# A change to a kernel

A Trainium2 kernel in Tile. Each change is traced through the code before it is run; then its result is given, and at the end why.

## The kernel

This version passes the check below. Parts that the changes do not touch are left out, as marked.

~~~python
import math
from contextlib import ExitStack
import numpy as np
import concourse.bass as bass
import concourse.tile as tile
from concourse import mybir
from concourse._compat import with_exitstack
F16 = mybir.dt.float16
F32 = mybir.dt.float32
I32 = mybir.dt.int32
AF = mybir.ActivationFunctionType
ALU = mybir.AluOpType
AX = mybir.AxisListType
PSUM = bass.MemoryType.PSUM
DRAM = bass.MemoryType.DRAM
P = 128
L = 2048
H = 512
NB = 8
NS = 64
NJ = L // P
G = 32
NG = H // G
GB = G * NB
HS = 16
EPS = 1e-5
SC = 32.0
SW = 64.0
LEV = 7
TCKW = dict(schedule_with_timeline_sim=True)
KT = H // P
JF = 4
QC = 4
BP = 2 * P
NQB = NJ // QC
FA11, FA12, FN22, FS1, FS2, FS3, FS4 = range(7)
FB11, FB22, FB21, FT1, FT3, FT2, FT4 = range(7)
UX, UY, UV, UZ = range(4)
FIRST = (((FA11, FB11, UX), (FS2, FT2, UY)), ((FS1, FT1, UV), (FS3, FT3, UZ)))
THEN = ((FA12, FB21, UX), (FN22, FT4, UZ), (FS4, FB22, UV))
ND1 = 3
ND = (2, 2, 3, 3, 3, 3) + (5,) * 10
QRE, QIM, B1, B2, P1, P2, LRE, LIM, STEP, DD = range(10)
@with_exitstack
def s4_gated_block(ctx, tc, a, dbg=None):
    nc = tc.nc
    V, S, T, Q = nc.vector, nc.scalar, nc.tensor, nc.gpsimd
    dma = nc.sync.dma_start
    const = ctx.enter_context(tc.tile_pool(name="const", bufs=1))
    dram = ctx.enter_context(tc.tile_pool(name="dram", bufs=1, space=DRAM))
    kpad = dram.tile([2, H // HS, 2 * P, HS], F16, name="kpad")
    y_d = dram.tile([NJ, P, H // HS, NB, HS], F32, name="y_d")
    x1_d = dram.tile([NJ, P, NB, H], F32, name="x1_d")
    z_d = dram.tile([NJ, P, NB, H], F32, name="z_d")
    u_d = dram.tile([NJ, P, H], F32, name="u_d")
    wf_d = dram.tile([7, P, 2, 7, 2, BP], F16, name="wf_d")
    uo_d = dram.tile([KT, P, 2, H], F16, name="uo_d")
    cst = const.tile([P, 2 * P + 3 * NJ + 2], F32, name="cst")
    dma(out=cst, in_=a["consts"])
# ... lines 60 to 67 left out
    kp = kctx.enter_context(tc.tile_pool(name="kp", bufs=1))
    pcol = kp.tile([P, 10], F32, name="pcol")
    dma(out=pcol, in_=a["pcol"])
    def col(i):
        return pcol[:, i : i + 1]
    at16 = kp.tile([P, 2, P], F16, name="at16")
    bm16 = kp.tile([P, 2, P], F16, name="bm16")
    aps = kp.tile([P, LEV + 1, 2, P], F16, name="aps")
    ch16 = kp.tile([P, 2, H], F16, name="ch16")
    unsc = const.tile([P, 1], F32, name="unsc")
    def split(hi, lo, src):
        S.activation(hi, src, AF.Copy)
        V.tensor_tensor(lo, src, hi, ALU.subtract)
    nhalf = const.tile([P, NB], F32, name="nhalf")
    V.memset(nhalf, -0.5)
    mu1 = kp.tile([P, NJ, NB], F32, name="mu1")
    rs1 = kp.tile([P, NJ, NB], F32, name="rs1")
    cb = kctx.enter_context(tc.tile_pool(name="cb", bufs=2))
    ectx, mctx, rctx, pctx = ExitStack(), ExitStack(), ExitStack(), ExitStack()
    ce = ectx.enter_context(tc.tile_pool(name="ce", bufs=1))
    cm = mctx.enter_context(tc.tile_pool(name="cm", bufs=1))
    cr = rctx.enter_context(tc.tile_pool(name="cr", bufs=2))
    xp = pctx.enter_context(tc.tile_pool(name="xs", bufs=2, side="right"))
    pm_ = kctx.enter_context(tc.tile_pool(name="pm", bufs=2, space=PSUM))
    with ExitStack() as sctx:
        sp = sctx.enter_context(tc.tile_pool(name="setup", bufs=1, side="right"))
        ps = sctx.enter_context(tc.tile_pool(name="setup_ps", bufs=2, space=PSUM))
        lamb = sp.tile([P, 2 * NS], F32, name="lamb")
        dma(out=lamb, in_=a["lamb"])
        prow = sp.tile([2, 3, 2, NS], F32, name="prow")
        dma(out=prow, in_=a["prow"])
        sg2 = sp.tile([2, 2], F32, name="sg2")
        dma(out=sg2, in_=a["sg2"])
        NQ = NJ
        dri = cb.tile([P, 2, NQ, NS], F32, name="dri", tag="m", bufs=4)
        ck = cb.tile([P, 3, H], F32, name="ck", tag="t0", bufs=3)
        craw, cs, kk = ck[:, 0], ck[:, 1], ck[:, 2]
        khz = cb.tile([P, 3, H], F16, name="khz", tag="t0", bufs=3)
# ... lines 106 to 110 left out
        stc = sp.tile([P, 1], F32, name="stc")
        V.tensor_scalar(stc, col(STEP), 1e-6, None, ALU.max)
        hs = sp.tile([P, 1], F32, name="hs")
        V.tensor_scalar(hs, stc, 0.5, None, ALU.mult)
        rhs_ = sp.tile([P, 1], F32, name="rhs_")
# ... lines 116 to 119 left out
        sth = sp.tile([P, NQ], F32, name="sth")
# ... lines 121 to 125 left out
        dss = cb.tile([P, 2, NQ, NS], F32, name="dss", tag="m", bufs=4)
# ... lines 127 to 131 left out
        dcat = cb.tile([P, NQ, 2, NS], F32, name="dcat", tag="m", bufs=4)
        Q.tensor_tensor(dcat[:, :, 0, :], dre, dsq, ALU.mult)
        V.tensor_tensor(dcat[:, :, 1, :], dim, dsq, ALU.mult)
        wc = sp.tile([P, 4], F32, name="wc")
        tw = sp.tile([P, 1], F32, name="tw")
        sb2 = sp.tile([P, 1], F32, name="sb2")
        for i, (x1, x2) in enumerate(((B1, B2), (P1, P2))):
# ... lines 139 to 142 left out
        dT = cb.tile([P, NQ, P], F32, name="dT", tag="m", bufs=4)
        for q in range(0, NQ, 4):
            ptr = ps.tile([P, 4, P], F32, name="ptr")
# ... lines 146 to 148 left out
        pk = ps.tile([P, NQ, 4], F32, name="pk", tag="ptr")
        for q in range(NQ):
            T.matmul(pk[:, q, :], lhsT=dT[:, q, :], rhs=wc, start=True, stop=True)
        def cinv(out, z, n, tag):
            w = z.shape[-1]
            sq = sp.tile([n, 2, w], F32, name="sq" + tag)
            V.tensor_tensor(sq, z, z, ALU.mult)
            den = sp.tile([n, w], F32, name="den" + tag)
            V.tensor_tensor(den, sq[:, 0, :], sq[:, 1, :], ALU.add)
            V.reciprocal(den, den)
            V.tensor_tensor(out[:, 0, :], z[:, 0, :], den, ALU.mult)
            V.scalar_tensor_tensor(out[:, 1, :], z[:, 1, :], -1.0, den, ALU.mult, ALU.mult)
        def cmul(out, x, y, n, tag):
            w = x.shape[-1]
            t1 = sp.tile([n, 2, w], F32, name="t1" + tag, tag=f"t1_{n}_{w}")
            t2 = sp.tile([n, 2, w], F32, name="t2" + tag, tag=f"t2_{n}_{w}")
            V.tensor_tensor(t1, x, y, ALU.mult)
            V.tensor_tensor(out[:, 0, :], t1[:, 0, :], t1[:, 1, :], ALU.subtract)
            V.tensor_tensor(t2[:, 0, :], x[:, 0, :], y[:, 1, :], ALU.mult)
            V.tensor_tensor(t2[:, 1, :], x[:, 1, :], y[:, 0, :], ALU.mult)
            V.tensor_tensor(out[:, 1, :], t2[:, 0, :], t2[:, 1, :], ALU.add)
        kc = sp.tile([P, NQ, 4], F32, name="kc")
        V.tensor_tensor(kc, pk, ccos[:, :, None].to_broadcast([P, NQ, 4]), ALU.mult)
        kd = sp.tile([P, 2, NQ], F32, name="kd")
        V.tensor_scalar(kd[:, 0, :], kc[:, :, 2], 1.0, None, ALU.add)
        V.tensor_copy(kd[:, 1, :], kc[:, :, 3])
        kn = sp.tile([P, 2, NQ], F32, name="kn")
        V.tensor_copy(kn, kc[:, :, 0:2].rearrange("p q c -> p c q"))
        ki = sp.tile([P, 2, NQ], F32, name="ki")
        cinv(ki, kd, P, "h")
        kap = sp.tile([P, 2, NQ], F32, name="kap")
        cmul(kap, kn, ki, P, "i")
        e2i = sp.tile([P, 2, NQ], F32, name="e2i")
        V.tensor_copy(e2i, cst[:, 2 * P : 2 * P + 2 * NJ].rearrange("p (c q) -> p c q", c=2))
        ek = sp.tile([P, 2, NQ], F32, name="ek")
        cmul(ek, kap, e2i, P, "j")
        r8 = sp.tile([P, NQ, 8], F32, name="r8")
# ... lines 186 to 191 left out
        psum_s = ps.tile([8, 2 * NS], F32, name="psum_s", tag="ptr")
        for q in range(NQ):
            T.matmul(psum_s, lhsT=r8[:, q, :], rhs=dcat[:, q].rearrange("p c n -> p (c n)"), start=(q == 0), stop=(q == NQ - 1))
        s8 = sp.tile([8, 2, 2, NS], F32, name="s8")
        V.tensor_copy(s8, psum_s.rearrange("p (c n) -> p c n", c=2)[:, :, None, :].to_broadcast([8, 2, 2, NS]))
        psw = ps.tile([P, P], F32, name="pt")
        for c in range(2):
            T.matmul(psw[:, 0:4], lhsT=s8[:, c].rearrange("p d n -> p (d n)"), rhs=ident[0:8, 4 * c : 4 * c + 4], start=(c == 0), stop=(c == 1))
        cf = sp.tile([P, 4], F32, name="cf")
# ... lines 201 to 204 left out
        wprod = sp.tile([P, 4], F32, name="wprod")
        V.tensor_tensor(wprod, psw[:, 0:4], cf, ALU.mult)
        sq16 = cb.tile([P, 16, P], F32, name="sq16", tag="t0", bufs=3)
        vv = sq16[:, LEV + 1]
        V.tensor_reduce(vv[:, 0:1], wprod, AX.X, ALU.add)
        pq = sp.tile([2, 2, 2, NS], F32, name="pq")
# ... lines 211 to 214 left out
        one_m = sp.tile([2, 2, NS], F32, name="one_m")
        hneg = sp.tile([P, 1], F32, name="hneg")
# ... lines 217 to 219 left out
        dgr = sp.tile([2, 2, NS], F32, name="dgr")
        cinv(dgr, one_m, 2, "a")
        dgp = sp.tile([2, 2, NS], F32, name="dgp")
        cmul(dgp, dgr, pq[:, 0], 2, "b")
        bv = sp.tile([2, 2, NS], F32, name="bv")
        cmul(bv, dgr, pq[:, 1], 2, "c")
        qdp = sp.tile([2, 2, NS], F32, name="qdp")
        cmul(qdp, dgp, pq[:, 1], 2, "d")
        ssum = sp.tile([2, 2, 1], F32, name="ssum")
        V.tensor_reduce(ssum, qdp, AX.X, ALU.add)
        s1 = sp.tile([2, 2, 1], F32, name="s1")
        V.tensor_scalar(s1[:, 0, :], ssum[:, 0, :], hs[0:2], 1.0, ALU.mult, ALU.add)
        V.tensor_scalar(s1[:, 1, :], ssum[:, 1, :], hs[0:2], None, ALU.mult)
        s1i = sp.tile([2, 2, 1], F32, name="s1i")
        cinv(s1i, s1, 2, "e")
        V.tensor_scalar(s1i, s1i, stc[0:2], -1.0, ALU.mult, ALU.mult)
        av = sp.tile([2, 2, NS], F32, name="av")
        tav = sp.tile([2, 2, NS], F32, name="tav")
# ... lines 238 to 242 left out
        omc = sp.tile([P, 2, 1], F32, name="omc")
        V.tensor_scalar(omc[:, 0, :], col(LRE), hneg, 1.0, ALU.mult, ALU.add)
        V.tensor_scalar(omc[:, 1, :], col(LIM), hneg, None, ALU.mult)
        dgc = sp.tile([P, 2, 1], F32, name="dgc")
        cinv(dgc, omc, P, "f")
        lc = sp.tile([P, 2, 1], F32, name="lc")
        V.tensor_scalar(lc[:, 0, :], col(LRE), stc, None, ALU.mult)
        V.tensor_scalar(lc[:, 1, :], col(LIM), stc, None, ALU.mult)
        dge = sp.tile([P, 2, 1], F32, name="dge")
        cmul(dge, dgc, lc, P, "g")
        ndge = sp.tile([P, 1], F32, name="ndge")
        V.tensor_scalar(ndge, dge[:, 1, :], -1.0, None, ALU.mult)
        def et(name):
            return sp.tile([P, P], F32, name=name, bufs=2)
        e, etr, atr = et("e"), et("etr"), sq16[:, 0]
        atrs = [atr]
        pe = ps.tile([P, P], F32, name="pe")
        T.matmul(pe, lhsT=av.rearrange("p c n -> p (c n)"), rhs=bv.rearrange("p c n -> p (c n)"), start=True, stop=True)
        pt = ps.tile([P, P], F32, name="pt")
# ... lines 262 to 267 left out
        def keep_a(lv, e):
            af = et("af")
            Q.tensor_tensor(af, e, ident, ALU.add)
            split(aps[:, lv, 0, :], aps[:, lv, 1, :], af)
        def double_v(lv, atr):
            n = 1 << lv
            pv = ps.tile([P, P], F32, name="pe")
            T.matmul(pv[:, 0:n], lhsT=atr, rhs=vv[:, 0:n], start=True, stop=True)
            V.tensor_copy(vv[:, n : 2 * n], pv[:, 0:n])
        keep_a(0, e)
        for lv in range(1, LEV + 1):
            pe = ps.tile([P, P], F32, name="pe")
            T.matmul(pe, lhsT=atr, rhs=e, start=True, stop=True)
            pt = ps.tile([P, P], F32, name="pt")
# ... lines 282 to 291 left out
        mx = sp.tile([P, 2], F32, name="mx")
# ... lines 293 to 296 left out
        mxx = sp.tile([P, 1], F32, name="mxx")
        V.tensor_tensor(mxx, mx[:, 0:1], mx[:, 1:2], ALU.max)
        V.tensor_scalar(mxx, mxx, 1e-30, None, ALU.max)
        pm = ps.tile([P, P], F32, name="pt")
        T.transpose(pm[0:1, :], mxx, ident)
        mrow = sp.tile([1, P], F32, name="mrow")
        V.tensor_reduce(mrow[:, 0:1], pm[0:1, :], AX.X, ALU.max)
        orow = sp.tile([1, P], F32, name="orow")
        V.memset(orow, 1.0)
        pm2 = ps.tile([P, P], F32, name="pe")
        T.matmul(pm2[:, 0:1], lhsT=orow, rhs=mrow[:, 0:1], start=True, stop=True)
        mall = sp.tile([P, 1], F32, name="mall")
        V.tensor_copy(mall, pm2[:, 0:1])
        V.tensor_scalar(mall.bitcast(I32), mall.bitcast(I32), 0x7F800000, None, ALU.bitwise_and)
        svi = sp.tile([P, 1], I32, name="svi")
# ... lines 312 to 316 left out
        pb = ps.tile([P, P], F32, name="pt")
# ... lines 318 to 321 left out
        pkk = ps.tile([P, H], F32, name="ptr")
        T.matmul(pkk, lhsT=vs, rhs=cs, start=True, stop=True)
        V.tensor_copy(kk, pkk)
        dsc = sp.tile([P, 1], F32, name="dsc")
# ... lines 326 to 330 left out
    WORDER = (0, 1, 2, 4, 5, 6, 3)
    wjob = {}
    def weight_pieces(w, i):
        sc = SW if w in (0, 1, 2, 3) else SW / 2
        def halves(dst, src, scale):
            S.activation(dst[0], src, AF.Copy, scale=scale)
            V.scalar_tensor_tensor(dst[1], src, scale, dst[0], ALU.mult, ALU.subtract)
        def load():
            wl = wjob[w, i] = FJ.tile([P, 2, H], F32, name="wl")
            dma(out=wl, in_=a["wt"][w].rearrange("(a k) p m -> p k a m", a=2)[:, i])
        def sums(part):
            wl = wjob[w, i]
            a11, a21, a12 = wl[:, 0, 0:BP], wl[:, 0, BP:], wl[:, 1, 0:BP]
            if part == 0:
                ws = wjob["s", w, i] = FJ.tile([P, 4, BP], F32, name="ws")
                V.tensor_tensor(ws[:, 0], a21, wl[:, 1, BP:], ALU.add)
                V.tensor_tensor(ws[:, 2], a11, a21, ALU.subtract)
            else:
                ws = wjob["s", w, i]
                V.tensor_tensor(ws[:, 1], ws[:, 0], a11, ALU.subtract)
                V.tensor_tensor(ws[:, 3], a12, ws[:, 1], ALU.subtract)
        def plain():
            wl = wjob.pop((w, i))
            wr = FJ.tile([P, 3, 2, BP], F16, name="wr")
            halves((wr[:, 0:2, 0], wr[:, 0:2, 1]), wl[:, :, 0:BP], sc)
            halves((wr[:, 2, 0], wr[:, 2, 1]), wl[:, 1, BP:], -sc)
            dma(out=wf_d[WORDER.index(w), :, i, 0:3], in_=wr)
        def summed():
            ws = wjob.pop(("s", w, i))
            wq = FJ.tile([P, 4, 2, BP], F16, name="wq")
            halves((wq[:, :, 0], wq[:, :, 1]), ws, sc)
            dma(out=wf_d[WORDER.index(w), :, i, 3:7], in_=wq)
        return load, lambda: sums(0), lambda: sums(1), plain, summed
    def out_pieces(i):
        def load():
            wl = wjob[7, i] = FJ.tile([P, 2, H], F32, name="wl")
            dma(out=wl, in_=a["wt"][7, 2 * i : 2 * i + 2].rearrange("k p m -> p k m"))
        def split_():
            wl = wjob.pop((7, i))
            wq = FJ.tile([P, 2, 2, H], F16, name="wq")
            S.activation(wq[:, :, 0], wl, AF.Copy, scale=SW / 2)
            V.scalar_tensor_tensor(wq[:, :, 1], wl, SW / 2, wq[:, :, 0], ALU.mult, ALU.subtract)
            dma(out=uo_d[2 * i : 2 * i + 2].rearrange("k p a m -> p k a m"), in_=wq)
        return load, lambda: None, lambda: None, lambda: None, split_
    def first_piece(gt, m):
        un = FJ.tile([P, H], F32, name="un")
        dma(out=un, in_=a["un"][gt, m])
        V.scalar_tensor_tensor(un, un, 1.0, c0r, ALU.mult, ALU.mult, accum_out=puc[:, gt, m : m + 1])
    def mm3(out, w, x, start=True, stop=True):
        T.matmul(out, lhsT=w(0), rhs=x(0), start=start, stop=False)
        T.matmul(out, lhsT=w(1), rhs=x(0), start=False, stop=False)
        T.matmul(out, lhsT=w(0), rhs=x(1), start=False, stop=stop)
    def lnstat(src, tag):
        n = len(src)
        st = FE.tile([P, n, 6], F32, name="st" + tag)
        mv = FE.tile([P, n, 2], F32, name="mv" + tag, bufs=2)
        rs = FE.tile([P, n], F32, name="rs" + tag, bufs=2)
        for i, v in enumerate(src):
            V.bn_stats(st[:, i], v)
        for i in range(n):
            V.bn_aggr(mv[:, i], st[:, i])
        V.tensor_scalar(rs, mv[:, :, 1], EPS, None, ALU.add)
        return n, mv, rs, tag
    def lnscale(s_, neg=True):
        n, mv, rs, tag = s_
        Q.tensor_tensor(rs, rs, nhalf[:, 0:n], ALU.pow)
        mu = mv[:, :, 0]
        if neg:
            mu = FE.tile([P, n], F32, name="nm" + tag, bufs=2)
            Q.tensor_tensor(mu, mv[:, :, 0], rs, ALU.mult)
            Q.tensor_scalar(mu, mu, -1.0, None, ALU.mult)
        return [(mu[:, i : i + 1], rs[:, i : i + 1]) for i in range(n)]
    xfs = {}
    def forms(q, t, i, xa, pt):
        for h in range(2):
            for k in range(KT):
                T.transpose(pt[h][:, k], xa[h][:, k * P : (k + 1) * P], ident)
        if i == 0:
            xfs[q, t] = (FT if t % 2 else FE).tile([P, 7, 2, 2, BP], F16, name="xf")
        xf, cs = xfs[q, t], slice(i * P, (i + 1) * P)
        b1 = FJ.tile([P, 2, 2, P], F32, name="b1", tag="un")
        ts = FJ.tile([P, 4, 2, P], F32, name="ts", tag="ws")
        for h in range(2):
            S.activation(b1[:, h], pt[h][:, 0:2], AF.Copy)
        V.tensor_tensor(ts[:, 0:2], pt[1].rearrange("p (a k) c -> p a k c", a=2), b1, ALU.subtract)
        V.tensor_tensor(ts[:, 2], pt[1][:, 2:4], ts[:, 0], ALU.subtract)
        V.tensor_tensor(ts[:, 3], ts[:, 2], pt[0][:, 2:4], ALU.subtract)
        for f, src in ((slice(0, 3, 2), pt[0].rearrange("p (a k) c -> p a k c", a=2)), (1, pt[1][:, 2:4]), (slice(3, 7), ts)):
            split(xf[:, f, 0, :, cs], xf[:, f, 1, :, cs], src)
    early, normed = {}, {}
    SE = H // HS - 4
    def early_tiles():
        ya = early["y"] = [cb.tile([P, 2, H // HS, 2, HS], F32, name="ya", tag="m", bufs=4) for _ in range(2)]
        xa = cb.tile([P, 2, 2, H], F32, name="xra", tag="t0", bufs=3)
        xb = FJ.tile([P, 2, H], F32, name="xr", tag="wl"), FE.tile([P, 2, H], F32, name="xrb", tag="y")
        for cj in range(QC):
            early[cj] = ya[cj % 2][:, cj // 2], xb[cj // 2] if cj % 2 else xa[:, cj // 2]
        for cj in (0, 2, 1, 3):
            dma(out=early[cj][1], in_=a["r"][0:2, cj * P : (cj + 1) * P].rearrange("t p h -> p t h"))
            dma(out=early[cj][0][:, 0:SE], in_=y_d[cj, :, 0:SE, 0:2])
    def early_y(sl, y):
        v = y.rearrange("p (c b) h -> p c b h", b=NB)
        for i in range(2):
            Q.tensor_copy(early["y"][i][:, :, sl], v[:, i:QC:2, 0:2])
    def early_row(t, parts=(0, 1)):
        st = early.setdefault(("st", t), {})
        def stat(cj):
            y = early[cj][0]
            if t:
                st[cj] = lnstat([y[:, :, t]], "y")
            else:
                sa = st.pop((cj, "a"))
                mv = FE.tile([P, 1, 2], F32, name="mvy", bufs=2)
                rs = FE.tile([P, 1], F32, name="rsy", bufs=2)
                V.bn_stats(sa[:, 1], y[:, SE:, t])
                V.bn_aggr(mv[:, 0], sa)
                V.tensor_scalar(rs, mv[:, :, 1], EPS, None, ALU.add)
                st[cj] = 1, mv, rs, "y"
            st[cj] = lnscale(st[cj], bool(t))[0]
        def sum_(cj):
            y, xr = early[cj]
            m, rs = st[cj]
            if t:
                S.activation(y[:, :, t], y[:, :, t], AF.Identity, scale=rs, bias=m)
            else:
                V.tensor_scalar(y[:, :, t], y[:, :, t], m, rs, ALU.subtract, ALU.mult)
            xv = xr[:, t].rearrange("p (g h) -> p g h", h=HS)
            Q.tensor_tensor(xv, y[:, :, t], xv, ALU.add)
        def xstat(cj):
            st[cj] = lnscale(lnstat([early[cj][1][:, t]], "x"), False)[0]
        def xnorm(cj):
            if cj == 1:
                normed["o"] = FJ.tile([P, 2, H], F32, name="xa1", tag="wq")
            x = normed[cj] = normed["o"][:, cj // 2] if cj % 2 else FE.tile([P, H], F32, name="xa", bufs=2)
            V.tensor_scalar(x, early[cj][1][:, t], *st[cj], ALU.subtract, ALU.mult)
        order = [(stat, 0), (stat, 2), (sum_, 0), (stat, 1), (sum_, 2), (stat, 3), (sum_, 1)]
        if t:
            order += [(sum_, 3)]
        else:
            order += [(xstat, 0), (sum_, 3), (xstat, 2), (xnorm, 0), (xstat, 1), (xnorm, 2), (xstat, 3), (xnorm, 1), (xnorm, 3)]
        if 0 in parts and not t:
            for cj in (0, 2, 1, 3):
                sa = st[cj, "a"] = FE.tile([P, 2, 6], F32, name="sa", bufs=4)
                V.bn_stats(sa[:, 0], early[cj][0][:, 0:SE, t])
        if 1 in parts:
            for f, cj in order:
                f(cj)
    JQ = 8
    JP = 2
    MAN = {mybir.EngineType.PE, mybir.EngineType.Activation, mybir.EngineType.DVE, mybir.EngineType.Pool}
    with ExitStack() as cctx:
        px = cctx.enter_context(tc.tile_pool(name="px", bufs=3, space=PSUM, reuse_waits="tile"))
        py = cctx.enter_context(tc.tile_pool(name="py", bufs=3, space=PSUM, reuse_waits="tile"))
        us, xs_, ms, t0s, xgs, pxs, pys, ys = ({} for _ in range(8))
        def stats(j):
            HB, nd = NB // 2, ND[j]
            mv = xp.tile([P, NB, 2], F32, name="mv")
            sm = xp.tile([P, 3, NB], F32, name="sm")
            ve = xp.tile([P, NB], F32, name="ve")
            st = xp.tile([P, NB, 6], F32, name="st")
            xh = []
            for i in range(2):
                tag = ("y", "xg", "y", "xg", "u2")[(2 * j + i) % 5]
                xh.append((cr if tag == "xg" else ce if tag == "u2" else cb).tile([P, HB, H], F32, name="xs", tag=tag, bufs=1 if tag == "u2" else 2))
# ... lines 495 to 500 left out
            for b in range(na):
                jk = xp.tile([P, H], F16, name="jk", bufs=1)
                S.activation(jk, row(nd + b), AF.Copy, accum_out=sm[:, 0, b : b + 1])
            S.mul(sm[:, 1, 0:na], sm[:, 0, 0:na], -1.0 / H)
            for b in range(na):
                jk = xp.tile([P, H], F16, name="jk", bufs=1)
# ... lines 507 to 512 left out
            xc = xp.tile([P, 2 * G, NB], F32, name="xc")
# ... lines 514 to 521 left out
        def load_x(g):
            us[g] = (cb, cr, ce)[g % 3].tile([P, NJ, 2, G, NB], F16, name="u", tag=f"u{g % 3}", bufs=1)
            for jq in range(NJ // JQ):
                xg = cr.tile([P, JQ, G, NB], F32, name="xg")
                dma(out=xg, in_=a["xr"][jq * JQ : (jq + 1) * JQ, :, g].rearrange("j p h b -> p j h b"))
                xgs[g, jq] = xg
# ... lines 528 to 542 left out
        def chain_in(g, j):
            if j == 0:
                xs_[g] = (ce, cb)[g % 2].tile([P, NJ - 1, 2, GB], F16, name="x", bufs=1)
            u = us[g].rearrange("p j i h b -> p j i (h b)")
            pxs[g, j] = px.tile([P, GB], F32, name="pxt")
            mm3(pxs[g, j], lambda i: bm16[:, i, :], lambda i: u[:, j, i, :], stop=(j == 0))
        def chain_hi(g, j):
            if j:
                for i in range(2):
                    T.matmul(pxs[g, j], lhsT=at16[:, i, :], rhs=xs_[g][:, j - 1, 0, :], start=False, stop=False)
        def chain_lo(g, j):
            x, pxt = xs_[g], pxs.pop((g, j))
            if j:
                T.matmul(pxt, lhsT=at16[:, 0, :], rhs=x[:, j - 1, 1, :], start=False, stop=True)
            split(x[:, j, 0, :], x[:, j, 1, :], pxt)
        def chain_step(g, j):
            chain_hi(g, j)
            chain_lo(g, j)
        def load_taps(g):
            for sl in (2 * g, 2 * g + 1):
                t0 = cb.tile([P, 2, P, HS], F16, name="t0", bufs=3)
                base = kpad[:, sl, 1 : P + 1, :]
                tap = bass.AP(base.tensor, base.offset, [[HS, P], [2 * P * H, 2], [1, P * HS]])
                dma(out=t0.rearrange("p i t h -> p i (t h)"), in_=tap)
                t0s[sl] = t0
                m = cb.tile([P, 2, P, HS], F16, name="m", bufs=4)
                Q.tensor_copy(m[:, :, 0:4, :], mb[:, :, :, sl * HS : (sl + 1) * HS])
                ms[sl] = m
        def tap_step(sl, lv, k):
            m, n = ms[sl], 1 << lv
            kw = min(n, 512 // HS)
            pmt = pm_.tile([P, 512], F32, name="pmt")
            pv = pmt[:, 0 : kw * HS]
            mm3(pv, lambda i: aps[:, lv, i, :], lambda i: m[:, i, k : k + kw, :].rearrange("p k h -> p (k h)"))
            split(m[:, 0, n + k : n + k + kw, :].rearrange("p k h -> p (k h)"),
                  m[:, 1, n + k : n + k + kw, :].rearrange("p k h -> p (k h)"), pv)
        def tap_steps(g):
            steps = [(lv, k) for lv in range(2, LEV) for k in range(0, 1 << lv, min(1 << lv, 512 // HS))]
            return [(sl, lv, k) for lv, k in steps for sl in (2 * g, 2 * g + 1)]
        def conv_mm(g, hg):
            u, x = us[g], xs_[g]
            if hg % 4 == 0:
                pys[g] = py.tile([P, 4, NJ * NB], F32, name="pyt")
            sl, hm = 2 * g + hg // HS, hg % HS
            t0, m = t0s[sl], ms[sl]
            o = pys[g][:, hg % 4, :]
            mm3(o, lambda i: t0[:, i, :, hm], lambda i: u[:, :, i, hg, :], stop=False)
            mm3(o[:, NB:], lambda i: m[:, i, :, hm], lambda i: x[:, :, i, hg * NB : (hg + 1) * NB], start=False)
        def conv_out(g, c4):
            h4 = c4 * 4 % HS
            sl = (g * G + c4 * 4) // HS
            if h4 == 0:
                ys[sl] = cb.tile([P, NJ * NB, HS], F32, name="y")
            y = ys[sl]
            S.activation(y[:, :, h4 : h4 + 4], pys[g].rearrange("p h c -> p c h"), AF.Gelu, scale=unsc)
            if h4 == HS - 4:
                dma(out=y_d[:, :, sl].rearrange("j p b h -> p j (b h)"), in_=y.rearrange("p (j b) h -> p j (b h)", b=NB))
        def weights(w):
            i = WORDER.index(w)
            wts[w] = (FW if i < 2 else FV if i == 2 else FT).tile([P, 2, 7, 2, BP], F16, name=f"w{w}", bufs=1)
            d = dma(out=wts[w], in_=wf_d[i])
        def conv_last(g):
            u, x = us[g], xs_[g]
            yt = {}
            for j0, j1, hn in ((0, JF, HS), (JF, NJ, 4)):
                n = j1 - j0
                for sl in (2 * g, 2 * g + 1):
                    t0, m = t0s[sl], ms[sl]
                    if j0 == 0:
                        yt[sl] = cb.tile([P, NJ * NB, HS], F32, name="y")
                    y = yt[sl][:, j0 * NB : j1 * NB]
                    for h0 in range(0, HS, hn):
                        pyt = py.tile([P, hn, n * NB], F32, name="pyt")
# ... lines 616 to 625 left out
                if j0 == 0:
                    early_row(0, (1,))
            for i in range(2):
                pt = [pm_.tile([P, KT, P], F32, name="pmt") for _ in range(2)]
                forms(0, 0, i, [normed[i], normed[i + 2]], pt)
            early_row(1)
            for cj in range(QC):
                dma(out=x1_d[cj, :, 0:2], in_=early[cj][1])
        mb = cm.tile([P, 2, 4, H], F16, name="mb")
        for k in range(4):
            pmt = pm_.tile([P, 512], F32, name="pmt")
            lv, src = ((0, None), (0, 0), (1, 0), (1, 1))[k]
            mm3(pmt, lambda i: aps[:, lv, i, :], lambda i: ch16[:, i, :] if src is None else mb[:, i, src, :])
            split(mb[:, 0, k, :], mb[:, 1, k, :], pmt)
        for g in range(2):
            us[g] = (cb, cr, ce)[g % 3].tile([P, NJ, 2, G, NB], F16, name="u", tag=f"u{g % 3}", bufs=1)
# ... lines 642 to 654 left out
        JS = (2, 5, 8, 12)
        work = {}
        def at(g, s_, f):
            work.setdefault((g, s_), []).append(f)
# ... lines 659 to 672 left out
        for g in range(NG):
            nxt, nn = g + 1 < NG, g < NG - 2
            ahead = g > 0 and nxt
            if g == 1:
                FJ = ctx.enter_context(tc.tile_pool(name="fj", bufs=1, side="right", reuse_waits="tile"))
                c0r = FJ.tile([P, H], F32, name="c0r")
                dma(out=c0r, in_=a["c0r"])
                puc = FJ.tile([P, 3, KT], F32, name="puc")
            if g == NG - 2:
                rctx.close()
                FW = ctx.enter_context(tc.tile_pool(name="fw", bufs=1, side="right", reuse_waits="tile"))
                for w in range(2):
                    weights(w)
            if not nxt:
                ectx.close()
                FV = ctx.enter_context(tc.tile_pool(name="fv", bufs=1, side="right", reuse_waits="tile"))
                FE = ctx.enter_context(tc.tile_pool(name="fe", bufs=1, side="right", reuse_waits="tile"))
                fcol = FE.tile([P, 4, KT], F32, name="fcol")
# ... lines 691 to 730 left out
    FT = ctx.enter_context(tc.tile_pool(name="ft", bufs=1, reuse_waits="tile"))
    pu = ctx.enter_context(tc.tile_pool(name="pu", bufs=3, space=PSUM, reuse_waits="tile"))
    pq_ = ctx.enter_context(tc.tile_pool(name="pq", bufs=1, space=PSUM, reuse_waits="tile"))
    xrs, xas, cds, units, gates, us_, cfs, heads = {}, {}, {}, {}, {}, {}, {}, {}
    def prep(q, tp, cj):
        c, s_ = QC * q + cj, {}
        def load():
            s_["y"] = FE.tile([P, H // HS, 2, HS], F32, name="y")
            dma(out=s_["y"], in_=y_d[c, :, :, 2 * tp : 2 * tp + 2])
            s_["x"] = FJ.tile([P, 2, H], F32, name="xr", tag="wl")
            dma(out=s_["x"], in_=a["r"][2 * tp : 2 * tp + 2, c * P : (c + 1) * P].rearrange("t p h -> p t h"))
        def stat():
            s_["s"] = lnstat([s_["y"][:, :, t] for t in range(2)], "y")
        def scale():
            s_["s"] = lnscale(s_["s"])
        def sum_():
            y, xr = s_["y"], s_["x"]
            for t, (nm, rs) in enumerate(s_["s"]):
                yv, xv = y[:, :, t], xr[:, t].rearrange("p (g h) -> p g h", h=HS)
                S.activation(yv, yv, AF.Identity, scale=rs, bias=nm)
                Q.tensor_tensor(xv, yv, xv, ALU.add)
        def store():
            dma(out=x1_d[c, :, 2 * tp : 2 * tp + 2], in_=s_["x"])
        return load, stat, scale, sum_, store
    def turn(q, t, i):
        xa, s_ = [], []
        def load():
            for h in range(2):
                x = FE.tile([P, H], F32, name="xa", bufs=2)
                dma(out=x, in_=x1_d[QC * q + i + 2 * h, :, t])
                xa.append(x)
        def stat():
            s_.append(lnstat(xa, "x"))
        def scale():
            s_.extend(lnscale(s_.pop()))
        def norm():
            for x, (nm, rs) in zip(xa, s_):
                S.activation(x, x, AF.Identity, scale=rs, bias=nm)
        def split_():
            pt = pq_.tile([P, 2, KT, P], F32, name="pt")
            forms(q, t, i, xa, [pt[:, h] for h in range(2)])
        return load, stat, scale, norm, split_
    def mms(u, prods, w, x, opens, stop):
        seen = set()
        n = [(f, b, d, k, i) for f, b, d in prods for k in range(2) for i in range(3)]
        for j, (f, b, d, k, i) in enumerate(n):
            bank = d // 2
            T.matmul(u[:, d], lhsT=w(f, b, i == 1, k), rhs=x(f, b, i == 2, k), start=opens and bank not in seen,
                     stop=stop and j == len(n) - 1, skip_group_check=True)
            seen.add(bank)
    def views(key):
        q, t, kind, n = key
        xf = xfs[q, t]
        if kind == "z":
            cs = slice(n * P, (n + 1) * P)
            return (lambda f, b, l, k: xf[:, b, int(l), k, cs], lambda f, b, l, k: wts[3][:, k, f, int(l)]), None
        ms = slice(n * P, (n + 1) * P)
        w, uw, cf = wts[kind], wts.get(4 + kind), cfs.get((q, t - 1))
        return ((lambda f, b, l, k: w[:, k, f, int(l), ms], lambda f, b, l, k: xf[:, b, int(l), k]),
                (lambda f, b, l, k: uw[:, k, f, int(l), ms], lambda f, b, l, k: cf[k][:, b, int(l)]))
    def places(key, prods):
        return [(f, b, {UV: UZ, UZ: UV}.get(d, d) if key[2] == "z" else d) for f, b, d in prods]
    def part_a(key):
        q, t, kind, n = key
        z = kind == "z"
        u = units[key] = pu.tile([P, 4, BP], F32, name="u")
        for pr in FIRST:
            mms(u, places(key, pr), *views(key)[0], True, not t or z)
        if t and not z:
            mms(u, FIRST[0][:1] + FIRST[1] + FIRST[0][1:], *views(key)[1], False, True)
        if z:
            if n == 0:
                gates["z"] = FJ.tile([P, 2, BP], F32, name="zc", tag="un")
            c22 = gates["z"][:, n]
        else:
            g = gates[key] = FJ.tile([P, 4, BP], F32, name="gate2", tag="wq") if kind == 2 else FT.tile([P, 4, BP], F32, name=f"gate{kind}")
            c22 = g[:, 2]
        z_, v_ = (UV, UZ) if z else (UZ, UV)
        u2 = u2p[:, len(u2s) % 2]
        u2s.append(key)
        S.activation(u2, u[:, UX], AF.Copy)
        V.tensor_tensor(u2, u2, u[:, UY], ALU.add)
        V.tensor_tensor(c22, u2, u[:, z_], ALU.add)
        V.tensor_tensor(c22, c22, u[:, v_], ALU.add)
        V.tensor_tensor(u[:, 2:4], u[:, 2:4], u2[:, None].to_broadcast([P, 2, BP]), ALU.add)
    def part_b(key):
        q, t, kind, n = key
        u, z = units.pop(key), kind == "z"
        wx, wc = views(key)
        mms(u, places(key, THEN), *wx, False, z or not t)
        if z:
            zt, zc = FT.tile([P, 3, BP], F32, name="zt"), gates["z"]
            S.activation(zt[:, 0], u[:, UX], AF.Copy)
            S.activation(zt[:, 1:3], u[:, 2:4], AF.Copy)
            def store():
                o = z_d[QC * q + n, :, t], z_d[QC * q + n + 2, :, t]
                dma(out=o[0], in_=zt[:, 0:2].rearrange("p a b -> p (a b)"))
                dma(out=o[1][:, 0:BP], in_=zt[:, 2])
                dma(out=o[1][:, BP:], in_=zc[:, n])
            return store
        if t:
            mms(u, THEN, *wc, False, True)
        g = gates[key]
        bs = (bias if t else bias0)[:, kind]
        act = lambda o, s_, b: S.activation(o, s_, AF.Tanh, scale=gsc[kind], bias=b)
        act(g[:, 2], g[:, 2], bs[:, n + 2 : n + 3])
        act(g[:, 0:2], u[:, 0:3:2], bs[:, n : n + 1])
        act(g[:, 3], u[:, UZ], bs[:, n + 2 : n + 3])
        if kind == 2:
            V.scalar_tensor_tensor(g, gates.pop((q, t, 1, n)), 1.0, g, ALU.add, ALU.mult)
        elif kind == 0:
            state(q, t, n)
    def state(q, t, n):
        f, ig = gates.pop((q, t, 0, n)), gates.pop((q, t, 2, n))
        if t == 0:
            cds[q, n] = FT.tile([P, 4, BP], F32, name=f"cd{n}")
# ... lines 847 to 858 left out
        cf = FT.tile([P, 7, 2, BP], F16, name=f"cf{n}", bufs=2 - n)
        cfs.setdefault((q, t), []).append(cf)
        parts = ((0, cd[:, 0]), (slice(3, 5), ts[:, 0:2]), (slice(5, 7), ts[:, 2:4]), (slice(1, 3), cd[:, 2:4]))
        for fs, src in parts:
            S.activation(cf[:, fs, 0], src, AF.Copy)
        for fs, src in parts:
            V.tensor_tensor(cf[:, fs, 1], src, cf[:, fs, 0], ALU.subtract)
    def last(q):
        end, uws, uo, us = q == NQB - 1, [], [], {}
        def load():
            if end:
                u4 = FE.tile([P, KT, 2, H], F16, name="uw", tag="xf")
                dma(out=u4, in_=uo_d.rearrange("k p a m -> p k a m"))
                uws.extend(u4[:, k] for k in range(KT))
                return
            for i, (pool, tag) in enumerate(((FJ, "wl"), (FE, "y"))):
                u2 = pool.tile([P, 2, 2, H], F16, name="uw", tag=tag)
                dma(out=u2, in_=uo_d[2 * i : 2 * i + 2].rearrange("k p a m -> p k a m"))
                uws.extend(u2[:, k] for k in range(2))
        def load_b():
            bo = FT.tile([P, H], F32, name="bo", tag="x1r", bufs=2)
            dma(out=bo, in_=a["bo"])
            uws.append(bo)
        def sums(cj):
            cf, i, cs = cfs[q, NB - 1], cj // 2, slice(cj % 2 * P, (cj % 2 + 1) * P)
            if end and cj % 2:
                u = us[cj - 1]
            else:
                u = pu.tile([P, 4, BP], F32, name="u").rearrange("p (a b) c -> p a (b c)", a=2)
            us[cj] = u
            ps = [(k, b) for k in range(KT) for b in (((FB11,) if i == 0 else (FB11, FT1)) if k < 2 else ((FB21,) if i == 0 else (FB22,)))]
            for n, (k, b) in enumerate(ps):
                mm3(u[:, cj % 2], lambda l: cf[k % 2][:, b, l, cs], lambda l: uws[k][:, l],
                    start=(n == 0), stop=(n == len(ps) - 1))
        def out(cj):
            p_ = us[cj][:, cj % 2]
            if end:
                V.scalar_tensor_tensor(p_, uws[KT], SW, p_, ALU.mult, ALU.add)
                us_[QC * q + cj] = p_
            else:
                u_ = FT.tile([P, H], F32, name="u_", tag="zr", bufs=4)
                S.activation(u_, p_, AF.Copy)
                if cj == 0:
                    S.mul(uws[KT], uws[KT], SW)
                Q.tensor_tensor(u_, u_, uws[KT], ALU.add)
                uo.append(u_)
        def store():
            for cj in range(QC):
                dma(out=u_d[QC * q + cj], in_=uo[cj])
        one = lambda f, cj: lambda: f(cj)
        return [load, load_b] + [one(f, cj) for cj in range(QC) for f in (sums, out)] + ([] if end else [store])
    def head(q, cj, t):
        c, s_ = QC * q + cj, {}
        def load():
            if c not in us_:
                us_[c] = FJ.tile([P, H], F32, name="ur", tag="wr")
                dma(out=us_[c], in_=u_d[c])
            s_["z"] = FT.tile([P, H], F32, name="zr", bufs=4)
            dma(out=s_["z"], in_=z_d[c, :, t])
        def sum_():
            Q.tensor_tensor(s_["z"], s_["z"], us_[c], ALU.add)
        def gate():
            S.activation(s_["z"], s_["z"], AF.Tanh, scale=1.0 / SW)
        def stat():
            s_["s"] = lnstat([s_["z"]], "h")
        def scale():
            s_["s"] = lnscale(s_["s"])[0]
        def load_x():
            s_["x"] = FT.tile([P, H], F32, name="x1r", bufs=2)
            dma(out=s_["x"], in_=x1_d[c, :, t])
        def out():
            nm, rs = s_["s"]
            S.activation(s_["z"], s_["z"], AF.Identity, scale=rs, bias=nm)
            Q.tensor_tensor(s_["x"], s_["x"], s_["z"], ALU.add)
        def store():
            dma(out=a["out"][c, :, t], in_=s_["x"])
        return load, sum_, gate, stat, scale, load_x, out, store
    def tail(q, cj, tp, n):
        c, s_ = QC * q + cj, {}
        def load():
            w = (0, 1, 2, 3, 5, 6)[n // 3]
            if n % 3 == 0:
                tails[w] = (FW if w < 2 else FV if w == 2 else FT).tile([P, 3, 2, H], F32, name="zz", tag=f"w{w}", bufs=1)
            s_["z"] = tails[w][:, n % 3]
            dma(out=s_["z"], in_=z_d[c, :, 2 * tp : 2 * tp + 2])
        def load_x():
            s_["x"] = (FT, FT, FJ, FJ, FJ, FE)[n % 6].tile([P, 2, H], F32, name="xx", tag=("gate0", "gate1", "wq", "wl", "ws", "y")[n % 6])
            dma(out=s_["x"], in_=x1_d[c, :, 2 * tp : 2 * tp + 2])
        def sum_():
            for i in range(2):
                z = s_["z"][:, i]
                V.tensor_tensor(z, z, us_[c], ALU.add)
                S.activation(z, z, AF.Tanh, scale=1.0 / SW)
        def stat():
            s_["s"] = lnscale(lnstat([s_["z"][:, i] for i in range(2)], "h"))
        def norm():
            for i, (nm, rs) in enumerate(s_["s"]):
                S.activation(s_["z"][:, i], s_["z"][:, i], AF.Identity, scale=rs, bias=nm)
        def out():
            for i in range(2):
                z, x = s_["z"][:, i], s_["x"][:, i]
                (V if n % 4 == 3 and i else Q).tensor_tensor(x, x, z, ALU.add)
        def store():
            dma(out=a["out"][c, :, 2 * tp : 2 * tp + 2], in_=s_["x"])
        return load, load_x, sum_, stat, norm, out, store
    tails = {}
    gsc = (0.5 / SW, 0.5 / SW, 1.0 / SW)
    bias = FE.tile([P, 3, KT], F32, name="bias")
    bias0 = FE.tile([P, 3, KT], F32, name="bias0")
    c0d = FE.tile([P, KT], F32, name="c0d")
# ... lines 969 to 973 left out
    u2p, u2s = FJ.tile([P, 2, BP], F32, name="u2p", tag="c0r"), []
    todo = {}
    def put(fs, base, ps):
        for f, p in zip(fs, ps):
            todo.setdefault(base + p, []).append(f)
    def go(p):
        for f in todo.pop(p, ()):
            f()
    steps = [(q, t) for q in range(NQB) for t in range(NB)]
    pairs = [(q, tp) for q in range(NQB) for tp in range(NB // 2)]
    chunks = [(g, cj) for g in range(1, len(pairs)) for cj in (0, 2, 1, 3)]
    PF, PL = ((1, 3, 4, 5, 6), (7, 9, 10, 12, 13)), ((5, 7, 8, 10, 11), (11, 13, 14, 15, 16))
    PT = PF + ((13, 16, 17, 19, 20),)
    when = [(0, p) for p in ((0, 2, 3, 4, 5), (5, 7, 8, 9, 10), (11, 13, 14, 15, 16))] + [(1, p) for p in PT]
    for n, (q, t) in enumerate(steps):
        if n > 1 and t:
            when += [(n, p) for p in (PT if t in (3, 5) else PL if t in (4, 6) or n == 2 else PF)]
    for n, (q, t) in enumerate(steps):
        b = 16 * n
        if n + 1 < len(steps):
            ps = ((2, 5, 6, 7, 8), (9, 10, 11, 12, 13)) if n else ((0, 1, 2, 3, 4), (5, 6, 8, 9, 11))
            for i in range(2):
                put(turn(*steps[n + 1], i), b, ps[i])
        if q and t == 0:
            put(last(q - 1), b, (-2, 4, 3, 5, 5, 7, 7, 9, 13, 14, 15))
        for (gp, cj), (n_, p) in zip(chunks, when):
            if n_ == n:
                put(prep(*pairs[gp], cj), b, p)
        if q and t:
            for i in range(5 if t < 5 else 4):
                r = 5 * t - 5 + i - max(t - 5, 0)
                put(head(q - 1, r // NB, r % NB), b, [1 + 3 * i + d for d in (0, 2, 4, 6, 8, 9, 10, 12)])
    put([lambda w=w: weights(w) for w in (3, 5, 6, 4)], 0, (1, 4, 7, 10))
    with tc.manual_schedule(engines=MAN | {mybir.EngineType.SP}):
        before = None
        for n, (q, t) in enumerate(steps):
            zs = [(q, t, "z", i) for i in range(2)]
            gs = [(q, t, gt, mp) for mp in range(2) for gt in (1, 2, 0)]
            def finish(key, p):
                st_ = part_b(key)
                if st_:
                    put([st_], p, [1 if n else 0])
            for sl, key in enumerate(zs + gs if n else gs + zs):
                p = 16 * n + 2 * sl
                part_a(key)
                go(p)
                late = n and t and sl == 2
                if sl == 3 and n and t:
                    finish(zs[1], p + 1)
                    before = gs[0]
                if before and not late:
                    finish(before, p + 1)
                if not late:
                    before = key
                go(p + 1)
                if n == 0 and sl == 7:
                    finish(before, p + 2)
                    before = None
        part_b(before)
        for p in sorted(todo):
            go(p)
        for f in last(NQB - 1):
            f()
        rows = [tail(NQB - 1, cj, tp, 4 * cj + tp) for cj in range(QC) for tp in range(NB // 2)]
        for n in range(len(rows) + 5):
            for st_, d in ((0, 0), (6, 5), (2, 1), (1, 2), (3, 2), (4, 3), (5, 3)):
                if 0 <= n - d < len(rows):
                    rows[n - d][st_]()
_CONSTS = {}
def _constants():
    if not _CONSTS:
        th = np.pi * (np.arange(L).reshape(P, NJ)) / L
        c = np.cos(th)
        c.reshape(-1)[L // 2] = 0.0
        s = np.sin(th)
        eye = np.eye(P)
        jm = np.zeros((P, P))
        jm[:NS, NS:] = -np.eye(NS)
        jm[NS:, :NS] = np.eye(NS)
        sgn = np.concatenate([-np.ones(NS), np.ones(NS)])[:, None]
        _CONSTS["consts"] = np.concatenate([eye, jm, c, s, -c, sgn, -sgn], axis=1).astype(np.float32)
        _CONSTS["sg2"] = np.array([[1.0, 0.0], [-1.0, 0.0]], np.float32)
    return _CONSTS
# ... lines 1057 to 1083 left out
def kernel(**inputs):
    import concourse.bacc as bacc
    from concourse.bass_utils import run_bass_kernel_spmd
    nc = bacc.Bacc("TRN2", target_bir_lowering=False, num_devices=1)
    arrays = {f"in_{k}": v for k, v in _arrays(inputs).items()}
    a = {k[3:]: nc.dram_tensor(k, v.shape, mybir.dt.from_np(v.dtype), kind="ExternalInput").ap() for k, v in arrays.items()}
    a["out"] = nc.dram_tensor("out", (NJ, P, NB, H), F32, kind="ExternalOutput").ap()
    with tile.TileContext(nc, **TCKW) as tc:
        s4_gated_block(tc, a)
    r = run_bass_kernel_spmd(nc, [arrays], core_ids=[0])
    return np.ascontiguousarray(r.results[0]["out"].transpose(2, 0, 1, 3)).reshape(NB, L, H)
~~~

## The check

Each version is built for the chip and then run in the instruction-level simulator with its race detector on. The run must end, and the outputs must be finite and agree with the reference within bounds. A version can fail by a data race, a semaphore race, a deadlock, NaN or inf, wrong values, a read of memory that it has not written, or a refusal by the build. The simulator fills memory that was never written with NaN and refuses most reads of bytes that still belong to an earlier tile. Tile gives a tile its slot at its first write; tiles of one tag take their slots in the order in which the code first writes them, while other ready work may be reordered; a deadlock over slots is found when the kernel is built.

## Change 1, to the kernel above

~~~diff
--- before.py
+++ after.py
@@ -455,7 +455,11 @@
             else:
                 V.tensor_scalar(y[:, :, t], y[:, :, t], m, rs, ALU.subtract, ALU.mult)
             xv = xr[:, t].rearrange("p (g h) -> p g h", h=HS)
-            Q.tensor_tensor(xv, y[:, :, t], xv, ALU.add)
+            x1 = xr[:, t]
+            if t and cj % 2 == 0:
+                x1 = FJ.tile([P, H], F32, name="x1e", tag="ws" if cj else "wr")
+            early["x1", cj] = x1
+            Q.tensor_tensor(x1.rearrange("p (g h) -> p g h", h=HS), y[:, :, t], xv, ALU.add)
         def xstat(cj):
             st[cj] = lnscale(lnstat([early[cj][1][:, t]], "x"), False)[0]
         def xnorm(cj):
@@ -630,7 +634,7 @@
                 forms(0, 0, i, [normed[i], normed[i + 2]], pt)
             early_row(1)
             for cj in range(QC):
-                dma(out=x1_d[cj, :, 0:2], in_=early[cj][1])
+                dma(out=x1_d[cj, :, 0], in_=early[cj][1][:, 0])
         mb = cm.tile([P, 2, 4, H], F16, name="mb")
         for k in range(4):
             pmt = pm_.tile([P, 512], F32, name="pmt")
@@ -732,12 +736,13 @@
     pu = ctx.enter_context(tc.tile_pool(name="pu", bufs=3, space=PSUM, reuse_waits="tile"))
     pq_ = ctx.enter_context(tc.tile_pool(name="pq", bufs=1, space=PSUM, reuse_waits="tile"))
     xrs, xas, cds, units, gates, us_, cfs, heads = {}, {}, {}, {}, {}, {}, {}, {}
-    def prep(q, tp, cj):
+    def prep(q, tp, cj, first):
         c, s_ = QC * q + cj, {}
         def load():
-            s_["y"] = FE.tile([P, H // HS, 2, HS], F32, name="y")
+            s_["y"] = (FT if first else FE).tile([P, H // HS, 2, HS], F32, name="y", tag="cd1" if first else "y")
             dma(out=s_["y"], in_=y_d[c, :, :, 2 * tp : 2 * tp + 2])
-            s_["x"] = FJ.tile([P, 2, H], F32, name="xr", tag="wl")
+        def load_x():
+            s_["x"] = (FT if first else FJ).tile([P, 2, H], F32, name="xr", tag="cf1" if first else "wl")
             dma(out=s_["x"], in_=a["r"][2 * tp : 2 * tp + 2, c * P : (c + 1) * P].rearrange("t p h -> p t h"))
         def stat():
             s_["s"] = lnstat([s_["y"][:, :, t] for t in range(2)], "y")
@@ -751,21 +756,23 @@
                 Q.tensor_tensor(xv, yv, xv, ALU.add)
         def store():
             dma(out=x1_d[c, :, 2 * tp : 2 * tp + 2], in_=s_["x"])
-        return load, stat, scale, sum_, store
+        return load, load_x, stat, scale, sum_, store
     def turn(q, t, i):
         xa, s_ = [], []
+        src = xa if q or t > 1 else [early["x1", i + 2 * h] for h in range(2)]
         def load():
             for h in range(2):
                 x = FE.tile([P, H], F32, name="xa", bufs=2)
-                dma(out=x, in_=x1_d[QC * q + i + 2 * h, :, t])
+                if src is xa:
+                    dma(out=x, in_=x1_d[QC * q + i + 2 * h, :, t])
                 xa.append(x)
         def stat():
-            s_.append(lnstat(xa, "x"))
+            s_.append(lnstat(src, "x"))
         def scale():
             s_.extend(lnscale(s_.pop()))
         def norm():
-            for x, (nm, rs) in zip(xa, s_):
-                S.activation(x, x, AF.Identity, scale=rs, bias=nm)
+            for x, v, (nm, rs) in zip(xa, src, s_):
+                S.activation(x, v, AF.Identity, scale=rs, bias=nm)
         def split_():
             pt = pq_.tile([P, 2, KT, P], F32, name="pt")
             forms(q, t, i, xa, [pt[:, h] for h in range(2)])
@@ -876,7 +883,7 @@
                 dma(out=u2, in_=uo_d[2 * i : 2 * i + 2].rearrange("k p a m -> p k a m"))
                 uws.extend(u2[:, k] for k in range(2))
         def load_b():
-            bo = FT.tile([P, H], F32, name="bo", tag="x1r", bufs=2)
+            bo = FE.tile([P, H], F32, name="bo", tag="xa", bufs=2) if end else FT.tile([P, H], F32, name="bo", tag="x1r", bufs=2)
             dma(out=bo, in_=a["bo"])
             uws.append(bo)
         def sums(cj):
@@ -936,13 +943,21 @@
     def tail(q, cj, tp, n):
         c, s_ = QC * q + cj, {}
         def load():
-            w = (0, 1, 2, 3, 5, 6)[n // 3]
+            w = (3, 1, 5, 2, 6, 0)[n // 3]
             if n % 3 == 0:
                 tails[w] = (FW if w < 2 else FV if w == 2 else FT).tile([P, 3, 2, H], F32, name="zz", tag=f"w{w}", bufs=1)
             s_["z"] = tails[w][:, n % 3]
             dma(out=s_["z"], in_=z_d[c, :, 2 * tp : 2 * tp + 2])
         def load_x():
-            s_["x"] = (FT, FT, FJ, FJ, FJ, FE)[n % 6].tile([P, 2, H], F32, name="xx", tag=("gate0", "gate1", "wq", "wl", "ws", "y")[n % 6])
+            i = (n + 3) % 9
+            if n == 15:
+                s_["x"] = tails[0][:, 1]
+            elif i < 3:
+                if i == 0:
+                    tails[4] = FT.tile([P, 3, 2, H], F32, name="xw", tag="w4", bufs=1)
+                s_["x"] = tails[4][:, i]
+            else:
+                s_["x"] = (FJ, FJ, FE, FT, FJ, FT)[i - 3].tile([P, 2, H], F32, name="xx", tag=("wl", "ws", "y", "gate1", "wq", "gate0")[i - 3])
             dma(out=s_["x"], in_=x1_d[c, :, 2 * tp : 2 * tp + 2])
         def sum_():
             for i in range(2):
@@ -982,28 +997,36 @@
     steps = [(q, t) for q in range(NQB) for t in range(NB)]
     pairs = [(q, tp) for q in range(NQB) for tp in range(NB // 2)]
     chunks = [(g, cj) for g in range(1, len(pairs)) for cj in (0, 2, 1, 3)]
-    PF, PL = ((1, 3, 4, 5, 6), (7, 9, 10, 12, 13)), ((5, 7, 8, 10, 11), (11, 13, 14, 15, 16))
-    PT = PF + ((13, 16, 17, 19, 20),)
-    when = [(0, p) for p in ((0, 2, 3, 4, 5), (5, 7, 8, 9, 10), (11, 13, 14, 15, 16))] + [(1, p) for p in PT]
+    at_ = lambda *p: [tuple(range(i, i + 6)) for i in p]
+    when = [(0, p) for p in at_(2, 7, 9)] + [(1, p) for p in at_(1, 6)]
     for n, (q, t) in enumerate(steps):
         if n > 1 and t:
-            when += [(n, p) for p in (PT if t in (3, 5) else PL if t in (4, 6) or n == 2 else PF)]
+            when += [(n, p) for p in at_(1, 6, *((11,) if t in (2, 3) or n == 4 else ()))]
+    end = last(NQB - 1)
+    rows = [tail(NQB - 1, cj, tp, 4 * cj + tp) for cj in range(QC) for tp in range(NB // 2)]
+    def early_store():
+        for cj in range(QC):
+            dma(out=x1_d[cj, :, 1], in_=early["x1", cj])
+    put([lambda: weights(3), early_store] + [lambda w=w: weights(w) for w in (5, 6, 4)], 0, (0, 1, 4, 7, 10))
     for n, (q, t) in enumerate(steps):
         b = 16 * n
         if n + 1 < len(steps):
-            ps = ((2, 5, 6, 7, 8), (9, 10, 11, 12, 13)) if n else ((0, 1, 2, 3, 4), (5, 6, 8, 9, 11))
+            ps = ((2, 5, 6, 7, 8), (9, 10, 11, 12, 13)) if n else ((0, 1, 2, 3, 5), (5, 6, 7, 8, 9))
             for i in range(2):
                 put(turn(*steps[n + 1], i), b, ps[i])
         if q and t == 0:
             put(last(q - 1), b, (-2, 4, 3, 5, 5, 7, 7, 9, 13, 14, 15))
+        if n == len(steps) - 1:
+            put(end[:2], b, (2, 3))
+            for i in range(3):
+                put(rows[i][:2], b, (8 + 2 * i, 9 + 2 * i))
         for (gp, cj), (n_, p) in zip(chunks, when):
             if n_ == n:
-                put(prep(*pairs[gp], cj), b, p)
+                put(prep(*pairs[gp], cj, n == 0 and cj != 1), b, p)
         if q and t:
             for i in range(5 if t < 5 else 4):
                 r = 5 * t - 5 + i - max(t - 5, 0)
                 put(head(q - 1, r // NB, r % NB), b, [1 + 3 * i + d for d in (0, 2, 4, 6, 8, 9, 10, 12)])
-    put([lambda w=w: weights(w) for w in (3, 5, 6, 4)], 0, (1, 4, 7, 10))
     with tc.manual_schedule(engines=MAN | {mybir.EngineType.SP}):
         before = None
         for n, (q, t) in enumerate(steps):
@@ -1012,8 +1035,8 @@
             def finish(key, p):
                 st_ = part_b(key)
                 if st_:
-                    put([st_], p, [1 if n else 0])
-            for sl, key in enumerate(zs + gs if n else gs + zs):
+                    put([st_], p, [1])
+            for sl, key in enumerate(zs + gs if n else gs[:5] + zs + gs[5:]):
                 p = 16 * n + 2 * sl
                 part_a(key)
                 go(p)
@@ -1026,18 +1049,14 @@
                 if not late:
                     before = key
                 go(p + 1)
-                if n == 0 and sl == 7:
-                    finish(before, p + 2)
-                    before = None
         part_b(before)
         for p in sorted(todo):
             go(p)
-        for f in last(NQB - 1):
+        for f in end[2:]:
             f()
-        rows = [tail(NQB - 1, cj, tp, 4 * cj + tp) for cj in range(QC) for tp in range(NB // 2)]
         for n in range(len(rows) + 5):
-            for st_, d in ((0, 0), (6, 5), (2, 1), (1, 2), (3, 2), (4, 3), (5, 3)):
-                if 0 <= n - d < len(rows):
+            for st_, d in ((0, -3), (1, -3), (6, 5), (2, 1), (3, 2), (4, 3), (5, 3)):
+                if 0 <= n - d < len(rows) and (st_ > 1 or n - d > 2):
                     rows[n - d][st_]()
 _CONSTS = {}
 def _constants():
~~~

### Trace

1. The diff, in order.
- `sum_`: for t=1 and even cj the sum goes to an FJ tile `x1e`, tag "wr" (cj 0) or "ws" (cj 2). `early["x1", cj]` names the result.
- `conv_last`: stores only `x1_d[cj, :, 0]`.
- `prep`: new argument `first` (FT tags "cd1", "cf1"), and a separate `load_x`.
- `turn`: for (0,1) reads `early["x1", ...]` instead of DRAM.
- `load_b`: at the end uses FE tag "xa".
- `tail`: new order of weight slots; x tiles in "w4", `tails[0][:, 1]` and six older tags.
- Schedule: new `when`, `early_store`, early `end[:2]` and `rows[0..2][:2]`; step 0 issues `gs[:5]+zs+gs[5:]`; tail loads run three rows ahead.

2. Sizes of reused slots. `x1e` is 512*4 = 2048 B, against 3072 B for "wr" and 4096 B for "ws". `prep` y is 4096 B against `cd1` 4*256*4 = 4096 B; xr is 4096 B against `cf1` 7*2*256*2 = 7168 B. `xw` is 12288 B against 14336 B for w4. No slot grows.

3. Does row 1 survive the closing of `kctx`? Even cj had xr in cb tag "t0"; now `x1e` is in FJ. Odd cj lie in `xb`: cj 1 in FJ "wl", cj 3 in FE "y". All four survive. `early_row(1)` overwrites the row-0 entries before `turn` is called, so `src` is row 1. `x1.rearrange("p (g h) -> p g h")` has the shape of `xv`, and the GpSimd operands are all SBUF, which is legal for that engine.

4. Who takes these slots next? Step 0 places turn i=0 at 0,1,2,3,5 and i=1 at 5,6,7,8,9. `early_store` is at 1. "ws" (cj 2) is last read by norm at 3; `forms` writes `ts` in "ws" at 5. "wl" and "y" (cj 1, 3) are last read by norm at 8; the cj=1 chunk starts at 9 ("y") and 10 ("wl"). "wr" is next used by `ur` after step 8. Every later writer is issued after all readers, and Tile orders it.

5. Is x1_d complete for its readers? t=0 is stored in `conv_last`, t=1 by `early_store` at 1. No `turn` reads these from DRAM; `head` reads them from step 9 on. Closed.

6. `first` chunks: cj 0 occupies 2..7 (load 2, load_x 3, stat 4, scale 5, sum 6, store 7). cj 2 occupies 7..12: y into "cd1" at 7 after the sum at 6, x into "cf1" at 8 after the store at 7. The real `cd1`/`cf1` arise in `state(0,0,1)`, reached when `gs[5]` finishes at 17. That is after 12.

7. Does each chunk land before its turn? Counts per step: 3,2,3,3,3,2,2,2, so 3,5,8,11,14,16,18,20. `turn(0,2)` loads at 18 (cj 0 and 2, stored at 7 and 12) and 25 (cj 1 stored at 14, cj 3 at 17+5=22). g=2 ends with chunk 7 at `(2, 11)`, stored at 48; `turn(0,4)` starts at 50. g=3 ends in step 4, needed at 82. For q=1 the sums are 22,25,28,30,32,34,36; g=6 (20..23) is ready before step 11 and g=7 before step 13. For q=3 they are 54,57,60: all 60 chunks are placed, the last in step 27, needed in step 29. No read meets unwritten DRAM.
Slot overlap: starts 1,6,11 give y sums at 5,10,15 and stores at 6,11,16, each before the next load or load_x. `last` loads at b-2=126 while step 7's last store is at 123.

8. Step 0's new order: z0 is sl 5, z1 sl 6, gs5 sl 7. z0 finishes at 13, its store at 14; z1 finishes at 15, its store at 16. `zt` is thus stored before z1 writes it. `zc` uses "un", first written at 10 after `b1` of the second forms at 9.
Can z1's store at 16, issued after `part_a` of step 1's z0 writes a new `zc`, deadlock? The DVE write waits for the DMA; the DMA needs `zt` and `zc` written by step 15, and no SP instruction in front of it needs the new write. No cycle. It captured the old `zc` in a local name.
gs5 finishes at 17, so `cfs[(0,0)]` has both halves before step 1's gates at sl 2. PSUM units reach at most 3 (z1, gs0, gs1 at sl 3), equal to `pu` bufs.

9. Early end loads at b=496. `u4` enters FE "xf" at +2; the FE `xf` belongs to t=6, whose last matmuls are issued when gs5 of step 30 finishes at +1. `bo` enters "xa" at +3; no turn remains. `uws` gets four entries, then bo, so `uws[KT]` holds. Heads keep "x1r" to themselves.

10. Rows 0..2 at +8..+13. zz replaces w3; the last z product is in `part_b` of z1 at +7. z_d for t 0..5 of chunk 12 is stored. The x tiles take "wl", "ws", "y"; chunks and forms are over.
Does `state(3,7,1)`, after the loop, need "ws"? The line that sets its `ts` is among the left-out lines. Were it tagged "ws", it would wait for row 1's x, which needs the sums of `last`, which need its `cf`: a cycle. The printed lines do not show it, so this stays open and is not assumed.

11. Tail loop. Row n loads at turn n-3 and stores at n+5. Row 9 reuses "wl" at 6, row 0 stored at 5; rows 10, 11 likewise; row 12 reuses "gate1" at 9, row 3 stored at 8; rows 13, 14 follow the same gap. w4 serves rows 6,7,8 once; row 15 uses `tails[0][:, 1]`, created by its own `load`, beside z in `[:, 0]`. Rows 0..2 are not loaded twice since n+3 > 2. gate0, gate1 and wq are free once `state(3,7,1)` is issued. The z add reads one PSUM operand, which is legal.

12. No printed line gives a race, an unwritten read or a cycle. The riskiest new accesses are row 1 kept in "ws"/"wl"/"y", closed by norm at 3 and 8 before the next writers at 5, 9 and 10. The remaining risk is a deadlock through the unseen `ts` in `state`. The forecast is a pass.

Verdict before the run: it passes the check (chance of passing: 75 in 100).

### Result

The version passed the check. It also gave the right result on a Trainium2 chip.

## Why change 1 passed

A near version deadlocked:

~~~text
DeadlockException: Deadlock detected!
  line 1095, in kernel: with tile.TileContext(nc, **TCKW) as tc:
~~~

From that version to this one (the hunks that bear on the fault; 2 others are left out):

~~~diff
--- before.py
+++ after.py
@@ -456,5 +456,9 @@
                 V.tensor_scalar(y[:, :, t], y[:, :, t], m, rs, ALU.subtract, ALU.mult)
             xv = xr[:, t].rearrange("p (g h) -> p g h", h=HS)
-            Q.tensor_tensor(xv, y[:, :, t], xv, ALU.add)
+            x1 = xr[:, t]
+            if t and cj % 2 == 0:
+                x1 = FJ.tile([P, H], F32, name="x1e", tag="ws" if cj else "wr")
+            early["x1", cj] = x1
+            Q.tensor_tensor(x1.rearrange("p (g h) -> p g h", h=HS), y[:, :, t], xv, ALU.add)
         def xstat(cj):
             st[cj] = lnscale(lnstat([early[cj][1][:, t]], "x"), False)[0]
@@ -629,4 +633,7 @@
                 pt = [pm_.tile([P, KT, P], F32, name="pmt") for _ in range(2)]
                 forms(0, 0, i, [normed[i], normed[i + 2]], pt)
+            early_row(1)
+            for cj in range(QC):
+                dma(out=x1_d[cj, :, 0], in_=early[cj][1][:, 0])
         mb = cm.tile([P, 2, 4, H], F16, name="mb")
         for k in range(4):
@@ -730,11 +737,11 @@
     pq_ = ctx.enter_context(tc.tile_pool(name="pq", bufs=1, space=PSUM, reuse_waits="tile"))
     xrs, xas, cds, units, gates, us_, cfs, heads = {}, {}, {}, {}, {}, {}, {}, {}
-    def prep(q, tp, cj):
+    def prep(q, tp, cj, first):
         c, s_ = QC * q + cj, {}
         def load():
-            s_["y"] = FE.tile([P, H // HS, 2, HS], F32, name="y")
+            s_["y"] = (FT if first else FE).tile([P, H // HS, 2, HS], F32, name="y", tag="cd1" if first else "y")
             dma(out=s_["y"], in_=y_d[c, :, :, 2 * tp : 2 * tp + 2])
         def load_x():
-            s_["x"] = FJ.tile([P, 2, H], F32, name="xr", tag="wl")
+            s_["x"] = (FT if first else FJ).tile([P, 2, H], F32, name="xr", tag="cf1" if first else "wl")
             dma(out=s_["x"], in_=a["r"][2 * tp : 2 * tp + 2, c * P : (c + 1) * P].rearrange("t p h -> p t h"))
         def stat():
@@ -753,5 +760,5 @@
     def turn(q, t, i):
         xa, s_ = [], []
-        src = xa if q or t > 1 else [early[i + 2 * h][1][:, t] for h in range(2)]
+        src = xa if q or t > 1 else [early["x1", i + 2 * h] for h in range(2)]
         def load():
             for h in range(2):
@@ -984,5 +999,5 @@
     chunks = [(g, cj) for g in range(1, len(pairs)) for cj in (0, 2, 1, 3)]
     at_ = lambda *p: [tuple(range(i, i + 6)) for i in p]
-    when = [(0, p) for p in at_(3, 8, 13)] + [(1, p) for p in at_(2, 8)]
+    when = [(0, p) for p in at_(2, 7, 9)] + [(1, p) for p in at_(1, 6)]
     for n, (q, t) in enumerate(steps):
         if n > 1 and t:
@@ -992,10 +1007,10 @@
     def early_store():
         for cj in range(QC):
-            dma(out=x1_d[cj, :, 0:2], in_=early[cj][1])
-    put([lambda: weights(3), lambda: early_row(1), early_store] + [lambda w=w: weights(w) for w in (5, 6, 4)], 0, (0, 0, 2, 5, 8, 11))
+            dma(out=x1_d[cj, :, 1], in_=early["x1", cj])
+    put([lambda: weights(3), early_store] + [lambda w=w: weights(w) for w in (5, 6, 4)], 0, (0, 1, 4, 7, 10))
     for n, (q, t) in enumerate(steps):
         b = 16 * n
         if n + 1 < len(steps):
-            ps = ((2, 5, 6, 7, 8), (9, 10, 11, 12, 13)) if n else ((2, 3, 4, 5, 6), (7, 8, 9, 10, 11))
+            ps = ((2, 5, 6, 7, 8), (9, 10, 11, 12, 13)) if n else ((0, 1, 2, 3, 5), (5, 6, 7, 8, 9))
             for i in range(2):
                 put(turn(*steps[n + 1], i), b, ps[i])
@@ -1008,5 +1023,5 @@
         for (gp, cj), (n_, p) in zip(chunks, when):
             if n_ == n:
-                put(prep(*pairs[gp], cj), b, p)
+                put(prep(*pairs[gp], cj, n == 0 and cj != 1), b, p)
         if q and t:
             for i in range(5 if t < 5 else 4):
~~~

The change could most easily have broken where row 1 waits in "wl" and "y" while the first chunks are prepared. The near version's message names no pair, but its printed lines close a cycle:
- Chunk 0 started at 3. Its y load took FE "y", which held `early[3]`, and its x load at 4 took FJ "wl", which held `early[1]`. Both tags have one slot.
- Its `stat` at 5, on DVE, needs that y load.
- The load needs the old tile's readers finished, and `turn` for i=1 reads it on DVE at 8 (norm at 10), behind the stat.

So DVE waits for the DMA and the DMA for later DVE work. Here `FT if first` puts chunks 0 and 2 in "cd1" and "cf1". The third chunk takes "y" at 9 and "wl" at 10, after norm at 8.

A second cycle is likely. There `early_row(1)` ran at 0 on cb tiles, after `part_a` had written an FT gate and `weights(3)` had been issued. If FT reuses cb's bytes, those writes wait for work behind them. Here `early_row(1)` runs in `conv_last`, and `x1e` moves the even rows to FJ. The closing of `kctx` and the addresses are not printed.

The deciding rule comes from the code and the check's text: in a fixed order, a slot's new writer must not precede, on an engine that waits for it, the old tile's last reader. Each fix alone: not run.

The trace in hindsight. Step 4 decided it: norm of the odd rows at 8, the third chunk's loads at 9 and 10. Step 6 adds that chunks 0 and 2 use "cd1" and "cf1" at 2 to 12, before `state(0,0,1)` at 17. Step 3 covers the even rows leaving cb. Recounted, the chunk totals 20, 36, 52 and 60 hold. Step 10 rested on left-out lines of `state` and left open whether `ts` takes "ws"; the pass shows that no build deadlock arises there. Step 3 took the closing of `kctx` from unprinted lines.

To carry over. When tiles kept from an earlier phase sit in single-slot tags under a manual schedule, list each one's last reader by position and engine. Check that the next writer of the tag, and every instruction that waits for it, is placed after that reader.
